# Scratch writes interleaved with the GpSimd gather stream of the edge phase

A Trainium2 kernel in raw Bass, reviewed for correctness before it was run.

## The reference

~~~python
import numpy as np
import jax
import jax.numpy as jnp
def _softmax(x, axis=-1):
    return jax.nn.softmax(x, axis=axis)
def _gelu(x):
    return jax.nn.gelu(x, approximate=True)
def _silu(x):
    return jax.nn.silu(x)
def _sigmoid(x):
    return jax.nn.sigmoid(x)
def _layernorm(x, axis=-1, eps=1e-05):
    m = jnp.mean(x, axis=axis, keepdims=True)
    v = jnp.var(x, axis=axis, keepdims=True)
    return (x - m) / jnp.sqrt(v + eps)
def _scatter_add(tgt, idx, src, axis=0):
    return tgt.at[idx].add(src)
def _segment_sum(src, seg, n):
    return jax.ops.segment_sum(src, seg, n)
kernel_name = 'mk_gps_d1_gnn_r8_47cd07'
def setup_inputs(seed: int=0):
    np.random.seed(seed)
    _w = jnp.asarray
    def _rec_inputs():
        import jax
        import jax.numpy as jnp
        _gk = jax.random.key(seed)
        x = -0.0003713 + 1 * jax.random.normal(jax.random.fold_in(_gk, 1), (6250, 256), jnp.float32)
        _s = jax.random.randint(jax.random.fold_in(_gk, 2), (50000,), 0, 6250, jnp.int32)
        _d = jax.random.randint(jax.random.fold_in(_gk, 3), (50000,), 0, 6250, jnp.int32)
        _loop = jnp.arange(6250, dtype=jnp.int32)
        src = jnp.concatenate([_s, _d, _loop])
        dst = jnp.concatenate([_d, _s, _loop])
        _o = jnp.argsort(dst, stable=True)
        src = src[_o]
        dst = dst[_o]
        edge_attr_256 = -8.16379e-05 + 0.999858 * jax.random.normal(jax.random.fold_in(_gk, 12), (106250, 256), jnp.float32)
        return (x, src, dst, edge_attr_256)
    x, src, dst, edge_attr_256 = _rec_inputs()
    def _L0_gnn_setup():
        import jax, jax.numpy as jnp
        import numpy as np
        N_SRC = 6250
        N_DST = 6250
        E = 50000
        D_IN = 256
        D_OUT = 256
        key = jax.random.key(seed)
        k1, k2, k3, k4, k5 = jax.random.split(key, 5)
        src_feats = jax.random.normal(k1, (N_SRC, D_IN), dtype=jnp.float32)
        edge_feats = jax.random.normal(k2, (E, D_IN), dtype=jnp.float32)
        src_idx = jax.random.randint(k3, (E,), 0, N_SRC, dtype=jnp.int32)
        dst_idx = jax.random.randint(k4, (E,), 0, N_DST, dtype=jnp.int32)
        fan_in, fan_out = (2 * D_IN, D_OUT)
        bound = np.sqrt(6.0 / (fan_in + fan_out))
        weights = jax.random.uniform(k5, (2 * D_IN, D_OUT), dtype=jnp.float32, minval=-bound, maxval=bound)
        h_bias = jnp.zeros((D_OUT,), dtype=jnp.float32)
        return {'src_feats': src_feats, 'edge_feats': edge_feats, 'src_idx': src_idx, 'dst_idx': dst_idx, 'weights': weights, 'h_bias': h_bias, 'num_dst': N_DST}
    _L0_gnn_all = _L0_gnn_setup()
    _L0_gnn_in = {k: v for k, v in _L0_gnn_all.items() if k in ('weights', 'h_bias')}
    del _L0_gnn_all
    def _L0_mix_setup():
        import jax, jax.numpy as jnp
        import numpy as np
        MIDC = 256
        HEADS = 8
        HEADC = MIDC // HEADS
        EPS = 1e-05
        def _ln(x, gamma, beta):
            mu = jnp.mean(x, axis=-1, keepdims=True)
            var = jnp.var(x, axis=-1, keepdims=True)
            return (x - mu) * jax.lax.rsqrt(var + EPS) * gamma + beta
        key = jax.random.key(seed)
        ks = jax.random.split(key, 8)
        B, HW, C = (8, 512, MIDC)
        s = 1.0 / np.sqrt(C)
        return {'x': jax.random.normal(ks[0], (B, HW, C), jnp.float32), 'w_qkv': jax.random.normal(ks[1], (C, 3 * C), jnp.float32) * s, 'b_qkv': jnp.zeros((3 * C,), jnp.float32), 'kln_g': jnp.ones((HEADC,), jnp.float32), 'kln_b': jnp.zeros((HEADC,), jnp.float32), 'vln_g': jnp.ones((HEADC,), jnp.float32), 'vln_b': jnp.zeros((HEADC,), jnp.float32), 'w1': jax.random.normal(ks[2], (C, C), jnp.float32) * s, 'b1': jnp.zeros((C,), jnp.float32), 'w2': jax.random.normal(ks[3], (C, C), jnp.float32) * s, 'b2': jnp.zeros((C,), jnp.float32)}
    _L0_mix_all = _L0_mix_setup()
    _L0_mix_in = {k: v for k, v in _L0_mix_all.items() if k in ('w_qkv', 'b_qkv', 'kln_g', 'kln_b', 'vln_g', 'vln_b', 'w1', 'b1', 'w2', 'b2')}
    del _L0_mix_all
    def _L0_ffn_setup():
        import math
        import jax, jax.numpy as jnp
        import numpy as np
        CAPACITY_FACTOR = 1.25
        TOP_K = 2
        LN_EPS = 1e-05
        def _layer_norm(x, gamma, beta):
            mu = jnp.mean(x, axis=-1, keepdims=True)
            var = jnp.var(x, axis=-1, keepdims=True)
            return (x - mu) * jax.lax.rsqrt(var + LN_EPS) * gamma + beta
        key = jax.random.key(seed)
        ks = jax.random.split(key, 4)
        B, S, D, F, E = (8, 512, 256, 512, 8)
        x = jax.random.normal(ks[0], (B, S, D), dtype=jnp.float32)
        Wr = jax.random.normal(ks[1], (D, E), dtype=jnp.float32) / np.sqrt(D)
        br = jnp.zeros((E,), jnp.float32)
        W1 = jax.random.normal(ks[2], (E, D, F), dtype=jnp.float32) / np.sqrt(D)
        b1 = jnp.zeros((E, F), jnp.float32)
        W2 = jax.random.normal(ks[3], (E, F, D), dtype=jnp.float32) / np.sqrt(F)
        b2 = jnp.zeros((E, D), jnp.float32)
        gamma = jnp.ones((D,), jnp.float32)
        beta = jnp.zeros((D,), jnp.float32)
        return {'x': x, 'Wr': Wr, 'br': br, 'W1': W1, 'b1': b1, 'W2': W2, 'b2': b2, 'gamma': gamma, 'beta': beta}
    _L0_ffn_all = _L0_ffn_setup()
    _L0_ffn_in = {k: v for k, v in _L0_ffn_all.items() if k in ('Wr', 'br', 'W1', 'b1', 'W2', 'b2', 'gamma', 'beta')}
    del _L0_ffn_all
    return {'x': x, 'src': src, 'dst': dst, 'edge_attr_256': edge_attr_256, 'L0_gnn_weights': _L0_gnn_in['weights'], 'L0_gnn_h_bias': _L0_gnn_in['h_bias'], 'L0_mix_w_qkv': _L0_mix_in['w_qkv'], 'L0_mix_b_qkv': _L0_mix_in['b_qkv'], 'L0_mix_kln_g': _L0_mix_in['kln_g'], 'L0_mix_kln_b': _L0_mix_in['kln_b'], 'L0_mix_vln_g': _L0_mix_in['vln_g'], 'L0_mix_vln_b': _L0_mix_in['vln_b'], 'L0_mix_w1': _L0_mix_in['w1'], 'L0_mix_b1': _L0_mix_in['b1'], 'L0_mix_w2': _L0_mix_in['w2'], 'L0_mix_b2': _L0_mix_in['b2'], 'L0_ffn_Wr': _L0_ffn_in['Wr'], 'L0_ffn_br': _L0_ffn_in['br'], 'L0_ffn_W1': _L0_ffn_in['W1'], 'L0_ffn_b1': _L0_ffn_in['b1'], 'L0_ffn_W2': _L0_ffn_in['W2'], 'L0_ffn_b2': _L0_ffn_in['b2'], 'L0_ffn_gamma': _L0_ffn_in['gamma'], 'L0_ffn_beta': _L0_ffn_in['beta']}
def reference(x, src, dst, edge_attr_256, L0_gnn_weights, L0_gnn_h_bias, L0_mix_w_qkv, L0_mix_b_qkv, L0_mix_kln_g, L0_mix_kln_b, L0_mix_vln_g, L0_mix_vln_b, L0_mix_w1, L0_mix_b1, L0_mix_w2, L0_mix_b2, L0_ffn_Wr, L0_ffn_br, L0_ffn_W1, L0_ffn_b1, L0_ffn_W2, L0_ffn_b2, L0_ffn_gamma, L0_ffn_beta):
    import jax
    import jax.numpy as jnp
    def _L0_gnn_ref(src_feats, edge_feats, src_idx, dst_idx, weights, h_bias, num_dst):
        import jax, jax.numpy as jnp
        import numpy as np
        N_SRC = 6250
        N_DST = 6250
        E = 50000
        D_IN = 256
        D_OUT = 256
        d = src_feats.shape[1]
        m = src_feats[src_idx] @ weights[:d] + edge_feats @ weights[d:]
        deg = jax.ops.segment_sum(jnp.ones((m.shape[0],), jnp.float32), dst_idx, num_segments=num_dst)
        norm = jnp.where(deg > 0, jax.lax.rsqrt(jnp.maximum(deg, 1.0)), 0.0)
        h = jax.ops.segment_sum(m * norm[dst_idx][:, None], dst_idx, num_segments=num_dst)
        return h + h_bias
    def _L0_mix_ref(x, w_qkv, b_qkv, kln_g, kln_b, vln_g, vln_b, w1, b1, w2, b2):
        import jax, jax.numpy as jnp
        import numpy as np
        MIDC = 256
        HEADS = 8
        HEADC = MIDC // HEADS
        EPS = 1e-05
        def _ln(x, gamma, beta):
            mu = jnp.mean(x, axis=-1, keepdims=True)
            var = jnp.var(x, axis=-1, keepdims=True)
            return (x - mu) * jax.lax.rsqrt(var + EPS) * gamma + beta
        B, HW, C = x.shape
        bias = x
        qkv = (x @ w_qkv + b_qkv).reshape(B, HW, HEADS, 3 * HEADC)
        qkv = qkv.transpose(0, 2, 1, 3)
        q, k, v = jnp.split(qkv, 3, axis=-1)
        k = _ln(k, kln_g, kln_b)
        v = _ln(v, vln_g, vln_b)
        kv = jnp.einsum('bhnd,bhne->bhde', k, v) / HW
        out = jnp.einsum('bhnd,bhde->bhne', q, kv)
        out = out.transpose(0, 2, 1, 3).reshape(B, HW, C)
        ret = out + bias
        h = jax.nn.gelu(ret @ w1 + b1, approximate=False)
        return h @ w2 + b2 + bias
    def _L0_ffn_ref(x, Wr, br, W1, b1, W2, b2, gamma, beta):
        import math
        import jax, jax.numpy as jnp
        import numpy as np
        CAPACITY_FACTOR = 1.25
        TOP_K = 2
        LN_EPS = 1e-05
        def _layer_norm(x, gamma, beta):
            mu = jnp.mean(x, axis=-1, keepdims=True)
            var = jnp.var(x, axis=-1, keepdims=True)
            return (x - mu) * jax.lax.rsqrt(var + LN_EPS) * gamma + beta
        B, S, D = x.shape
        E = Wr.shape[1]
        N = B * S
        K = TOP_K
        logits = jnp.mean(x, axis=1) @ Wr + br
        routing_weights = jax.nn.softmax(logits, axis=-1)
        capacity = float(math.ceil(N * CAPACITY_FACTOR / E))
        expected_loads = routing_weights.sum(axis=0) * (N / B)
        scale = jnp.where(expected_loads > capacity, capacity / expected_loads, 1.0)
        routing_weights = jax.nn.softmax(routing_weights * scale, axis=-1)
        rw_tok = jnp.broadcast_to(routing_weights[:, None, :], (B, S, E)).reshape(N, E)
        top_w, top_i = jax.lax.top_k(rw_tok, K)
        top_w = jax.nn.softmax(top_w, axis=-1)
        xf = x.reshape(N, D)
        h = jax.nn.gelu(jnp.einsum('nd,edf->enf', xf, W1) + b1[:, None, :], approximate=False)
        y = jnp.einsum('enf,efd->end', h, W2) + b2[:, None, :]
        w_dense = jnp.zeros((N, E), x.dtype).at[jnp.arange(N)[:, None], top_i].add(top_w)
        out = jnp.einsum('ne,end->nd', w_dense, y).reshape(B, S, D)
        out = _layer_norm(out + x, gamma, beta)
        return out
    xn = _layernorm(x, axis=-1)
    x = x + _L0_gnn_ref(xn, edge_attr_256, src, dst, L0_gnn_weights, L0_gnn_h_bias, 6250) + _L0_mix_ref(xn[None], L0_mix_w_qkv, L0_mix_b_qkv, L0_mix_kln_g, L0_mix_kln_b, L0_mix_vln_g, L0_mix_vln_b, L0_mix_w1, L0_mix_b1, L0_mix_w2, L0_mix_b2)[0]
    x = x + _L0_ffn_ref(_layernorm(x, axis=-1)[None], L0_ffn_Wr, L0_ffn_br, L0_ffn_W1, L0_ffn_b1, L0_ffn_W2, L0_ffn_b2, L0_ffn_gamma, L0_ffn_beta)[0]
    return x
_drawn_inputs = setup_inputs
def setup_inputs(seed=0):
    import zlib
    import numpy as np
    out = dict(_drawn_inputs(seed))
    spreads = {'L0_gnn_h_bias': (0.0, 0.1),
     'L0_mix_b_qkv': (0.0, 0.297),
     'L0_mix_kln_g': (1.0, 0.6),
     'L0_mix_kln_b': (0.0, 0.502),
     'L0_mix_vln_g': (1.0, 0.6),
     'L0_mix_vln_b': (0.0, 0.452),
     'L0_mix_b1': (0.0, 0.293),
     'L0_mix_b2': (0.0, 0.1),
     'L0_ffn_br': (0.0, 0.1),
     'L0_ffn_b1': (0.0, 0.634),
     'L0_ffn_b2': (0.0, 0.427),
     'L0_ffn_gamma': (1.0, 0.2),
     'L0_ffn_beta': (0.0, 0.271)}
    factors = {}
    for name, (base, spread) in spreads.items():
        noise = np.random.default_rng([zlib.crc32(name.encode()), seed]).standard_normal(out[name].shape)
        drawn = base * np.exp(spread * noise) if base else spread * noise
        out[name] = jnp.asarray(drawn.astype(out[name].dtype))
    for name, factor in factors.items():
        out[name] = (out[name] * factor).astype(out[name].dtype)
    return out
~~~

## The kernel before

This version passed the check below.

Parts that the change does not touch are left out, as marked.

~~~python
from contextlib import ExitStack
import concourse.bass as bass
from concourse import mybir
ALU = mybir.AluOpType
ACT = mybir.ActivationFunctionType
AX = mybir.AxisListType.X
F32 = mybir.dt.float32
F32R = mybir.dt.float32r
I32 = mybir.dt.int32
U32 = mybir.dt.uint32
ds = bass.ds
P = 128
N = 6250
D = 256
E = 106250
KC = D // P
TN = 125
NT = N // TN
CN = 2 * TN
NC = NT // 2
CW = 256
W = 32
ST = P // W
TS = 3
SE = P * TS
GT = ST * TS
GE = P * GT
FS = E // SE
FULL = FS * SE
FRESH = E - FULL
NS = FS + 1
NG = -(-NS // ST)
NQ = NG * TS
COLS = NS * TS
assert (NG - 1) * ST + 1 == NS
RS = 6
RC = 4
RN = RC * CN
PLANES = 2 * KC + 1
PASSES = NT
HEADS = 8
HC = D // HEADS
GR = 2 * HEADS
EX = 8
F = 512
FC = 2 * F // P
EPS = 1e-5
CAPACITY = float(-(-N * 5 // (4 * EX)))
BLK = 10
BLK_DVE = 2
RAW = RS
NB = NT // BLK
XN = 2
XC = 6
KV0 = 2
FOLD = KV0 + 2 * NT + 4
DONE = [min(NG, -(-(((c + 1) * CN * E) // (N * SE) + 4) // ST)) for c in range(NC)]
FIRST = -(-(FOLD + 10) // TS)
FIN = []
for c in range(NC):
    FIN.append(max(DONE[c] + 2, FIN[-1] + 1 if c else 0, FIRST + 1 - (-6 * c // 5)))
MIX = []
for c in range(NC):
    MIX.append(max(TS * FIRST - 3 + TS * 6 * c // 5, TS * (FIN[c - XC] + 5) if c >= XC else 0))
STEPS = FIN[-1] + 4
assert MIX[0] >= FOLD + 7 and all(m <= TS * g - 3 for m, g in zip(MIX, FIN)) and len(set(MIX)) == NC
EMPTIED = [sum(d + 1 <= g for d in DONE) for g in range(NG)]
assert len(set(DONE)) == NC and all(EMPTIED[g] >= sum(d <= g for d in DONE[:-1]) - 1 for g in range(NG))
MASKED = 1.0e6
def wait_past(eng, semaphore, value):
    if not (isinstance(value, int) and value <= 0):
        eng.wait_ge(semaphore, value)
def gps_layer(nc, x, src_l, dst_l, edges, wgnn, hbias, wkv_l, wq_t, bkv_l, bq_l, kln_g, kln_b, vln_g, vln_b,
              w1, b1_l, w2, b2, wr, br, fw1, fb1_l, fw2, fb2, gamma, beta, out):
    ctx = ExitStack()
    with ctx:
        def alloc(stack):
            return lambda name, shape, dt=F32: stack.enter_context(nc.sbuf_tensor(name, shape, dt))
        def sem(name):
            return ctx.enter_context(nc.semaphore(name))
        table = nc.dram_tensor("xn_table", [N, D], F32, kind="Internal").ap()
        base_d = nc.dram_tensor("base_rows", [N, D], F32, kind="Internal").ap()
        xt_d = nc.dram_tensor("xt_cols", [NC, P, KC * CN], F32, kind="Internal").ap()
        sb = alloc(ctx)
        ident = sb("ident", [P, P])
        ones = sb("ones", [P, P])
        r2 = sb("r2", [TN, NT])
        nmr2 = sb("nmr2", [TN, NT])
        x2 = sb("x2", [TN, NT, D])
        half = sb("half", [TN, BLK])
        ok_i = sb("ok_i", [1, 1], I32)
        wr_sb = sb("wr_sb", [P, KC, EX])
        mean_c = sb("mean_c", [P, KC])
        mean_p = sb("mean_p", [P, KC, NC])
        rt = sb("rt", [1, 16, EX])
        rs = sb("rs", [1, 16])
        top_i = sb("top_i", [1, EX], U32)
        sums = ExitStack()
        sbs = alloc(sums)
        acc = sbs("acc", [P, PLANES, RN + W])
        edge_phase = ExitStack()
        sbe = alloc(edge_phase)
        ring = sbe("ring", [P, RS, ST, 2 * D])
        s32 = sbe("s32", [P, 3, GT, W])
        pair = sbe("pair", [P, ST, W])
        counts = sbe("counts", [P, 2, P], F32R)
        ones_r = sbe("ones_r", [P, P], F32R)
        iota = sbe("iota", [P, P])
        rel = sbe("rel", [P, COLS])
        src_sb = sbe("src_sb", [P, COLS], I32)
        idx = sbe("idx", [P, GT], I32)
        bwide = sbe("bwide", [P, NS])
        brow = sbe("brow", [1, NS], I32)
        okc = sbe("okc", [P, 8])
        nrm = sbe("nrm", [P, CN])
        nrmc = sbe("nrmc", [P, 1])
        st6n = sbe("st6n", [TN, 2, 6])
        mvn = sbe("mvn", [TN, 2, 2])
        ven = sbe("ven", [TN, 2])
        sdn = sbe("sdn", [TN, 2])
        fl = sbe("fl", [P, 2 * D])
        fl_t = sbe("fl_t", [P, 4, P])
        wg = sbe("wg", [P, 4, D])
        lns = sbe("lns", [P, 4, HC])
        lncol = sbe("lncol", [P, 1])
        bq = sbe("bq", [P, KC])
        b1c = sbe("b1c", [P, KC])
        bm = sbe("bm", [P, KC])
        brows = sbe("brows", [TN, D])
        block_mask = sbe("block_mask", [P, P])
        kv_t = sbe("kv_t", [P, KC, P])
        xch = sbe("xch", [TN, XC, 2, D])
        xnr = sbe("xnr", [TN, XN, 2, D])
        xle = sbe("xle", [TN, 2, D])
        xte = sbe("xte", [P, 2, KC, CN])
        xt = sbe("xt", [P, 2, KC, CN])
        st6 = sbe("st6", [TN, BLK, 6])
        mvs = sbe("mvs", [TN, 2, BLK, 2])
        ve = sbe("ve", [TN, 2, BLK])
        sdx = sbe("sdx", [TN, 2, BLK])
        st6g = sbe("st6g", [P, RAW * ST, 6])
        mvg = sbe("mvg", [P, RAW * ST, 2])
        veg = sbe("veg", [P, RAW * ST])
        sdg = sbe("sdg", [P, RAW * ST])
        rg = sbe("rg", [P, RAW * ST])
        nmrg = sbe("nmrg", [P, RAW * ST])
        r1 = sbe("r1", [TN, NT])
        nmr1 = sbe("nmr1", [TN, NT])
        tab_in = sbe("tab_in", [1, 3])
        zcol0 = sbe("zcol0", [P, 1])
        wq_sb = sbe("wq_sb", [P, KC, D])
        w1_sb = sbe("w1_sb", [P, KC, D])
        p_sb = sbe("p_sb", [P, KC, D])
        kv_part = ExitStack()
        sbk = alloc(kv_part)
        ksum = sbk("ksum", [TN, 2 * D])
        wstage = sbk("wstage", [P, KC, 2 * D])
        bkv = sbk("bkv", [TN, 2 * D])
        xc = sbk("xc", [TN, 2 * D])
        kvn = sbk("kvn", [TN, 2, 2 * D])
        lnst = sbk("lnst", [TN, 4, GR])
        hrows = sbk("hrows", [TN, D])
        iota_i = sbk("iota_i", [P, P], I32)
        wmean = sbk("wmean", [P, KC * GR])
        kv_part.close()
        mix_part = ExitStack()
        sbm = alloc(mix_part)
        w2_sb = sbm("w2_sb", [P, KC, D])
        hm = sbm("hm", [P, KC, CN])
        mix_part.close()
        edge_phase.close()
        sums.close()
        sbx = alloc(ctx)
        xtl = sbx("xtl", [P, 2, KC, CN])
        fw1_st = sbx("fw1_st", [P, 2, KC, F])
        fw2_st = sbx("fw2_st", [P, 2, FC // 2, D])
        fw1_hi = sbx("fw1_hi", [P, KC, 2 * F], F32R)
        fw1_lo = sbx("fw1_lo", [P, KC, 2 * F], F32R)
        fw2_hi = sbx("fw2_hi", [P, FC, D], F32R)
        fw2_lo = sbx("fw2_lo", [P, FC, D], F32R)
        fb1c = sbx("fb1c", [P, FC])
        fb2r = sbx("fb2r", [1, 2, D])
        grow = sbx("grow", [TN, D])
        berow = sbx("berow", [TN, D])
        b2w = sbx("b2w", [TN, D])
        wts = sbx("wts", [P, 2])
        xl = sbx("xl", [TN, 2, 2, D])
        xf_hi = sbx("xf_hi", [P, KC, CW], F32R)
        xf_lo = sbx("xf_lo", [P, KC, CW], F32R)
        h32 = sbx("h32", [P, FC, CW])
        h_hi = sbx("h_hi", [P, 2, FC, CW], F32R)
        h_lo = sbx("h_lo", [P, 2, FC, CW], F32R)
        xlb = sbx("xlb", [TN, 2, 2, D])
        xb = sbx("xb", [TN, 2, 2, D])
        o_sb = sbx("o_sb", [TN, 2, 2, D])
        res = sbx("res", [TN, 2, 2, D])
        st6x = sbx("st6x", [TN, 2, 6])
        mvx = sbx("mvx", [TN, 2, 2])
        vex = sbx("vex", [TN, 2, 2])
        nmx = sbx("nmx", [TN, 2, 2])
        rx = sbx("rx", [TN, 2, 2])
        bnx = sbx("bnx", [TN, 2, 2])
        bank = [ctx.enter_context(nc.psum_tensor(f"bank{b}", [P, 512], F32)) for b in range(2)]
        ps_t = ctx.enter_context(nc.psum_tensor("ps_t", [P, 1024], F32))
        bank += [ps_t[:, 0:512], ps_t[:, 512:1024]]
        bank += [ctx.enter_context(nc.psum_tensor(f"bank{b}", [P, 512], F32)) for b in range(4, 8)]
        ps_seg = [bank[0], bank[1]]
        ps_y, ps_f, ps_xt, ps_kv, ps_acc = bank[3:8]
        DEG = P
        sum_row = kvn[0:1, :, :].rearrange("p a (b d) -> p (a b) d", d=D)
        x_all = x2
        floor = fl[0:1, 0:NS]
        laps = kvn[:, :, :].rearrange("p a d -> p (a d)")[0:1, 0:2 * NS].rearrange("p (a s) -> p a s", a=2)
        planes = ps_t[:, 0:PLANES * P].rearrange("p (c n) -> p c n", c=PLANES)
        ring_flat = ring[:, :, :, :].rearrange("p r s d -> p (r s d)")
        dst_i = wg[:, :, :].rearrange("p c n -> p (c n)")[:, 0:COLS].bitcast(I32)
        rel_tmp = wstage[:, :, :].rearrange("p c n -> p (c n)")[:, 0:COLS]
        rel_s = rel[:, :].rearrange("p (s k) -> p s k", k=TS)
        ge32 = ring_flat[:, 0:GT * D].rearrange("p (k d) -> p k d", d=D)
        gx32 = ring_flat[:, GT * D:2 * GT * D].rearrange("p (k d) -> p k d", d=D)
        ghot = ring_flat[:, 2 * GT * D:2 * GT * D + GT * P].rearrange("p (k n) -> p k n", n=P)
        def wide(ap, n, m):
            return ap.unsqueeze(2).broadcast_to([ap.shape[0], n, m])
        s_dst, s_src, s_wkv, s_par = (sem(f"s_{n}") for n in ("dst", "src", "wkv", "par"))
        s_w2, s_rw, s_fb = s_wkv, s_src, s_par
        W2, ROUTER, FFN_ROWS = 16 * 2 + 16, 16 + 32, 16 * 11 + 16 * 6
        s_load = [sem(f"s_load{b}") for b in range(NB)]
        s_x = s_load
        s_st, s_mv, s_vx0, s_sx0, s_rc0, s_r1, s_xn, s_xnp, s_tab, s_zero = (sem(f"s_{n}") for n in (
            "st", "mv", "vx0", "sx0", "rc0", "r1", "xn", "xnp", "tab", "zero"))
        s_gst, s_gmv, s_gve, s_gsd, s_grc, s_gr, s_raw = (sem(f"s_{n}") for n in ("gst", "gmv", "gve", "gsd", "grc", "gr", "raw"))
        s_id, s_const, s_iota, s_mask, s_d, s_dp, s_rel, s_wprep, s_ok, s_lap = (sem(f"s_{n}") for n in (
            "id", "const", "iota", "mask", "d", "dp", "rel", "wprep", "ok", "lap"))
        s_e, s_gat = ([sem(f"s_{n}{u}") for u in range(RS)] for n in ("e", "gat"))
        s_hot, s_pr, s_cnt, s_seg, s_fl, s_tp, s_acc = (sem(f"s_{n}") for n in ("hot", "pr", "cnt", "seg", "fl", "tp", "acc"))
        s_xm = [sem(f"s_xm{u}") for u in range(XN)]
        s_row = [sem(f"s_row{u}") for u in range(XC)]
        s_xt, s_xev, s_kvp, s_xc, s_sq, s_ve, s_sd, s_kd, s_kvn, s_ks, s_kva = (
            sem(f"s_{n}") for n in ("xt", "xev", "kvp", "xc", "sq", "ve", "sd", "kd", "kvn", "ks", "kva"))
        s_c, s_cp, s_cs = (sem(f"s_{n}") for n in ("c", "cp", "cs"))
        s_hp, s_hg, s_mp, s_b1, s_bs = (sem(f"s_{n}") for n in ("hp", "hg", "mp", "b1", "bs"))
        s_sums, s_br = (sem(f"s_{n}") for n in ("sums", "br"))
        s_ge, s_gi, s_gg, s_gv, s_gp, s_pa, s_pp, s_pv, s_carry = (sem(f"s_{n}") for n in (
            "ge", "gi", "gg", "gv", "gp", "pa", "pp", "pv", "carry"))
        s_prj, s_park, s_emp, s_spill, s_scale, s_pn, s_ps, s_sqd, s_nrm, s_x2, s_fs, s_fv, s_sdn, s_nrm2, s_r2, s_ne, s_tr, s_xe = (sem(f"s_{n}") for n in (
            "prj", "park", "emp", "spill", "scale", "pn", "ps", "sqd", "nrm", "x2", "fs", "fv", "sdn", "nrm2", "r2", "ne", "tr", "xe"))
        s_te = [sem(f"s_te{u}") for u in range(2)]
        s_rd, s_rp, s_ra, s_rm, s_top = (sem(f"s_{n}") for n in ("rd", "rp", "ra", "rm", "top"))
        s_fw1, s_fw2 = s_load[0:2], s_load[2:4]
        FW = 32 + 16
        s_b2w, s_w1h, s_w1l, s_w2s, s_w2h, s_w2l, s_bp = (sem(f"s_{n}") for n in (
            "b2w", "w1h", "w1l", "w2s", "w2h", "w2l", "bp"))
        s_xl2, s_xlb, s_xb, s_g2, s_od, s_rn, s_res, s_out = ([sem(f"s_{n}{u}") for u in range(2)] for n in (
            "xl2", "xlb", "xb", "g2", "od", "rn", "res", "out"))
        s_tl = [sem(f"s_tl{u}") for u in range(2)]
        s_xfh, s_xfl, s_g1, s_gel, s_hh, s_hl, s_xs, s_vx, s_rx, s_bnx, s_rg = (sem(f"s_{n}") for n in (
            "xfh", "xfl", "g1", "gel", "hh", "hl", "xs", "vx", "rx", "bnx", "rg"))
        block = ctx.enter_context(nc.Block())
        TABLE_DONE = 32 * NB
        def strips(t):
            return range(ST) if t < NG - 1 else range(1)
        def column(t, j, i):
            return (t * ST + j) * TS + i
        def arrived(q):
            u = q % RS
            return 16 * sum(len(strips(p // TS)) for p in range(u, q + 1, RS))
        def loaded(q):
            return 16 * (q // RS + 1)
        def strips_before(t):
            return ST * t
        def kv_at(q, lag):
            n, r = divmod(q - KV0 - lag, 2)
# ... lines 273 to 296 left out
        PER_PASS = (NG - 1) * GT + TS
        GE_PASS = 16 * (NG - 1) + 32
# ... lines 299 to 320 left out
                    step(i * 2 + u, u, i)
            for c in range(NC - 3, NC):
                step(c, c % 2, c // 2)
        @block.sync
        def _(sp):
            by_node = lambda a: a.rearrange("(p t) d -> p t d", t=NT)
            sp.dma_start(src_sb[:, :], src_l).then_inc(s_src, 16)
            sp.dma_start(dst_i, dst_l).then_inc(s_dst, 16)
            for b in range(NB):
                for a, z in ((0, 112), (112, TN)):
                    sp.dma_start(x_all[a:z, b * BLK:(b + 1) * BLK, :], by_node(x)[a:z, b * BLK:(b + 1) * BLK, :]).then_inc(s_x[b], 16)
            for b in range(NB):
                sp.wait_ge(s_xn, (BLK - BLK_DVE) * (b + 1))
                sp.wait_ge(s_xnp, BLK_DVE * (b + 1))
                for a, z in ((0, 112), (112, TN)):
                    sp.dma_start(by_node(table)[a:z, b * BLK:(b + 1) * BLK, :], x_all[a:z, b * BLK:(b + 1) * BLK, :]).then_inc(s_tab, 16)
            def edge_load(q):
                t, i = divmod(q, TS)
                u = q % RS
                wait_past(sp, s_seg, q - RS + 1)
                if t < NG - 1:
                    rows = edges[t * GE:(t + 1) * GE, :].rearrange("(j p k) d -> p j k d", p=P, k=TS)[:, :, i, :]
                    sp.dma_start(ring[:, u, :, D:2 * D], rows).then_inc(s_e[u], 16)
                else:
                    rows = edges[FULL + i:E:TS, :]
                    sp.dma_start(ring[0:rows.shape[0], u, 0, D:2 * D], rows).then_inc(s_e[u], 16)
            def mix_load(c):
                pair = lambda a: a[c * CN:(c + 1) * CN, :].rearrange("(t p) d -> p t d", p=TN)
                if c >= XN:
                    sp.wait_ge(s_xt, NT + c - XN + 1)
                    sp.wait_ge(s_b1, 2 * (c - XN) + 1)
                sp.dma_start(xnr[:, c % XN, :, :], pair(table)).then_inc(s_xm[c % XN], 16)
                if c >= XC:
                    sp.wait_ge(s_row[xslot(c)], stored(c - XC))
                    sp.wait_ge(s_x2, c - XC + 1)
                sp.dma_start(xch[:, xslot(c), :, :], pair(x)).then_inc(s_row[xslot(c)], 16)
            for q in range(RAW):
                edge_load(q)
            sp.wait_ge(s_rel, 1)
            sp.dma_start(wstage[:, :, :], wkv_l.rearrange("(c p) d -> p c d", p=P)).then_inc(s_wkv, 16)
            sp.dma_start(bkv[:, :], bkv_l.partition_broadcast(TN)).then_inc(s_wkv, 16)
            for j, row in enumerate((kln_g, vln_g, kln_b, vln_b)):
                sp.dma_start(lns[:, j, :], row.partition_broadcast(P)).then_inc(s_par, 16)
            sp.dma_start(wg[:, :, :], wgnn.rearrange("(c p) d -> p c d", p=P)).then_inc(s_par, 16)
            sp.dma_start(wq_sb[:, :, :], wq_t.rearrange("(c p) d -> p c d", p=P)).then_inc(s_par, 16)
            sp.dma_start(bq[:, :], bq_l).then_inc(s_par, 16)
            sp.dma_start(w1_sb[:, :, :], w1.rearrange("(c p) d -> p c d", p=P)).then_inc(s_par, 16)
            sp.dma_start(b1c[:, :], b1_l).then_inc(s_par, 16)
            sp.dma_start(brows[:, :], b2.partition_broadcast(TN)).then_inc(s_par, 16)
            sp.dma_start(hrows[:, :], hbias.partition_broadcast(TN)).then_inc(s_par, 16)
            sp.dma_start(wr_sb[:, :, :], wr.rearrange("(c p) e -> p c e", p=P)).then_inc(s_rw, 16)
            sp.dma_start(rt[0:1, 0, :], br.partition_broadcast(1)).then_inc(s_rw, 16)
            sp.wait_ge(s_tab, TABLE_DONE)
            for q in range(TS * STEPS):
                if RAW <= q < NQ:
                    edge_load(q)
                if q == FOLD:
                    sp.wait_ge(s_kva, NT)
                    sp.dma_start(w2_sb[:, :, :], w2.rearrange("(c p) d -> p c d", p=P)).then_inc(s_w2, 16)
                if mix_at(q, 0) is not None:
                    mix_load(mix_at(q, 0))
            def group(it, k, g, width):
                sp.wait_ge(s_gp, it + 1)
                if width == GT:
                    sp.dma_start(ge32[:, :, :].rearrange("p (j i) d -> p j (i d)", i=TS),
                                 edges[ds(g * GE, GE), :].rearrange("(j p i) d -> p j (i d)", p=P, i=TS)).then_inc(s_ge, 16)
                else:
                    whole = FRESH // TS
                    sp.dma_start(ge32[0:whole, 0:TS, :].rearrange("p i d -> p (i d)"),
                                 edges[FULL:FULL + whole * TS, :].rearrange("(p i) d -> p (i d)", i=TS)).then_inc(s_ge, 16)
                    sp.dma_start(ge32[whole:whole + 1, 0:FRESH - whole * TS, :], edges[FULL + whole * TS:E, :].unsqueeze(0)).then_inc(s_ge, 16)
            def again(n):
                c = n - NC
                sp.wait_ge(s_xe, n)
                sp.wait_ge(s_row[xslot(n)], stored(n) - 16)
                sp.dma_start(xch[:, xslot(n), :, :], base_d[c * CN:(c + 1) * CN, :].rearrange("(t p) d -> p t d", p=TN)).then_inc(s_row[xslot(n)], 16)
                if n == 2 * NC - 1:
                    for c in range(NC):
                        sp.wait_ge(s_row[xslot(c)], stored(NC + c))
                    for u in range(2):
                        sp.wait_ge(s_te[u], 16 * len(range(u, 2 * NC, 2)))
            general(sp, group, after=again)
            sp.wait_ge(s_sums, 1)
            def fetch_turned(c):
                sp.wait_ge(s_te[c % 2], 16 * (c // 2 + 1))
                wait_past(sp, s_xfl, c - 1)
                sp.dma_start(xtl[:, c % 2, :, :], xt_d[c, :, :].rearrange("p (o n) -> p o n", o=KC)).then_inc(s_tl[c % 2], 16)
            fetch_turned(0)
            for c in range(NC - XC, NC):
                sp.wait_ge(s_row[xslot(c)], stored(c))
            for u in range(2):
                sp.wait_ge(s_te[u], 16 * len(range(u, NC, 2)))
            fetch_turned(1)
            sp.wait_ge(s_top, 1)
            chosen = [sp.value_load(top_i[0:1, j:j + 1], min_val=0, max_val=EX - 1) for j in range(2)]
            for j, e in enumerate(chosen):
                sp.dma_start(fw1_st[:, j, :, :], fw1[ds(e, 1), :, :].rearrange("e (c p) f -> p (e c) f", p=P)).then_inc(s_fw1[j], 16)
            for j, e in enumerate(chosen):
                sp.dma_start(fb1c[:, j * (FC // 2):(j + 1) * (FC // 2)],
                             fb1_l[ds(e, 1), :, :].rearrange("e p f -> p (e f)")).then_inc(s_fb, 16)
                sp.dma_start(fb2r[0:1, j, :], fb2[ds(e, 1), :]).then_inc(s_fb, 16)
            for j, e in enumerate(chosen):
                sp.dma_start(fw2_st[:, j, :, :], fw2[ds(e, 1), :, :].rearrange("e (f p) d -> p (e f) d", p=P)).then_inc(s_fw2[j], 16)
            sp.dma_start(grow[:, :], gamma.partition_broadcast(TN)).then_inc(s_fb, 16)
            sp.dma_start(berow[:, :], beta.partition_broadcast(TN)).then_inc(s_fb, 16)
            def store(c):
                rows = out[c * CN:(c + 1) * CN, :].rearrange("(t p) d -> p t d", p=TN)
                sp.wait_ge(s_res[c % 2], c // 2 + 1)
                sp.dma_start(rows, res[:, c % 2, :, :]).then_inc(s_out[c % 2], 16)
            fetch_turned(2)
            for c in range(NC):
                if c + 3 < NC:
                    fetch_turned(c + 3)
                store(c)
            sp.wait_ge(s_out[0], 16 * (NC - NC // 2))
            sp.wait_ge(s_out[1], 16 * (NC // 2))
        @block.gpsimd
        def _(pool):
            pool.memset(ident[:, :], 0.0).then_inc(s_id, 1)
            pool.memset(zcol0[:, :], 0.0).then_inc(s_const, 1)
            pool.memset(ones[:, :], 1.0).then_inc(s_const, 1)
            pool.wait_ge(s_id, 1)
            pool.affine_select(out=ident[:, :], in_=ident[:, :], compare_op=ALU.not_equal, fill=1.0, base=0,
                               pattern=[[-1, P]], channel_multiplier=1).then_inc(s_id, 1)
            pool.memset(ones_r[:, :].bitcast(F32), 1.0).then_inc(s_const, 1)
            pool.memset(half[:, :], -0.5).then_inc(s_const, 1)
            pool.memset(tab_in[:, :], 1.0).then_inc(s_const, 1)
            pool.iota(iota_i[:, :], [[1, P]], base=0, channel_multiplier=0).then_inc(s_iota, 1)
            pool.memset(block_mask[:, :], 0.0).then_inc(s_mask, 1)
            pool.wait_ge(s_mask, 1)
            for j in range(P // HC):
                pool.memset(block_mask[j * HC:(j + 1) * HC, j * HC:(j + 1) * HC], 1.0 / N).then_inc(s_mask, 1)
            pool.wait_ge(s_mask, 1 + P // HC)
            pool.memset(xt[:, :, :, :], 0.0).then_inc(s_const, 1)
            edges_of = [0] + [min(ST * d, NS) for d in DONE[:-1]] + [NS]
            for c in range(NC):
                pool.memset(floor[0:1, edges_of[c]:edges_of[c + 1]], float(CN * c)).then_inc(s_const, 1)
            def gather(to, index, done, rows=table):
                pool.indirect_dma_start(
                    out=to, out_offset=None, in_=rows,
                    in_offset=bass.IndirectOffsetOnAxis(ap=index, axis=0),
                ).then_inc(done, 16)
            pool.wait_ge(s_src, 16)
            for q in range(RAW):
                t, i = divmod(q, TS)
                for j in range(ST):
                    c = column(t, j, i)
                    gather(ring[:, q, j, 0:D], src_sb[:, c:c + 1], s_gat[q], x)
            pool.wait_ge(s_tab, TABLE_DONE)
            for q in range(RAW, NQ):
                t, i = divmod(q, TS)
                wait_past(pool, s_seg, q - RS + 1)
                for j in strips(t):
                    c = column(t, j, i)
                    gather(ring[:, q % RS, j, 0:D], src_sb[:, c:c + 1], s_gat[q % RS])
            def group(it, k, g, width):
                pool.wait_ge(s_gp, it + 1)
                pool.sem_inc(s_carry, 1)
                pool.tensor_copy(idx[:, 0:width], src_sb[:, ds(g * GT, width)]).then_inc(s_gi, 1)
                pool.wait_ge(s_gi, it + 1)
                pool.sem_inc(s_carry, 1)
                for c in range(width):
                    gather(gx32[:, c, :], idx[:, c:c + 1], s_gg)
            def end(k):
                pool.wait_ge(s_gp, (k + 1) * NG + 1)
                pool.sem_inc(s_carry, 1)
                pool.inc_swdge_sem([s_gg], [16 * PER_PASS], mode="sub")
            general(pool, group, end=end)
            pool.wait_ge(s_sums, 1)
            pool.wait_ge(s_top, 1)
            pool.wait_ge(s_b2w, 1)
            pool.wait_ge(s_fb, FFN_ROWS)
            def residual(c, u, i):
                pool.wait_ge(s_xl2[u], i * 2 + 2)
                wait_past(pool, s_od[u], i)
                pool.tensor_tensor(xlb[:, u, :, :], xl[:, u, :, :], b2w[:, :].unsqueeze(1).broadcast_to([TN, 2, D]),
                                   ALU.add).then_inc(s_xlb[u], 1)
            def step(c, u, i):
                if not (isinstance(c, int) and c + 1 >= NC):
                    residual(c + 1, 1 - u, i + u)
                wait_past(pool, s_res[u], i)
                pool.tensor_tensor(xb[:, u, :, :], x2[:, ds(c * 2, 2), :], berow[:, :].unsqueeze(1).broadcast_to([TN, 2, D]),
                                   ALU.add).then_inc(s_xb[u], 1)
                pool.wait_ge(s_vx, c * 2 + 2)
                wait_past(pool, s_bnx, c)
                pool.tensor_tensor(rx[:, u, :], vex[:, u, :], half[:, 0:2], ALU.pow).then_inc(s_rx, 1)
                pool.wait_ge(s_rx, c + 1)
                pool.tensor_tensor(bnx[:, u, :], nmx[:, u, :], rx[:, u, :], ALU.mult).then_inc(s_bnx, 1)
            residual(0, 0, 0)
            chunks(pool, step)
        @block.scalar
        def _(act):
            def copy(o, i):
                return nc.scalar.activation(o, i, ACT.Copy)
            def empty(a, z):
                return copy(acc[:, :, a:z], zcol0[:, :].unsqueeze(2).broadcast_to([P, PLANES, z - a]))
            act.wait_ge(s_const, 1)
            empty(0, RN + W).then_inc(s_zero, 1)
            act.wait_ge(s_const, 6 + NC)
            nc.scalar.activation(tab_in[:, 1:2], tab_in[:, 0:1], ACT.Sqrt)
            def block_roots(b):
                act.wait_ge(s_vx0, b + 1)
                nc.scalar.activation(sdx[:, b % 2, :], ve[:, b % 2, :], ACT.Sqrt).then_inc(s_sx0, 1)
            block_roots(0)
            for b in range(NB):
                act.wait_ge(s_r1, b + 1)
                for j in range(BLK - BLK_DVE):
                    t = b * BLK + j
                    if j == BLK - BLK_DVE - 1 and b + 1 < NB:
                        block_roots(b + 1)
                    nc.scalar.activation(x_all[:, t, :], x_all[:, t, :], ACT.Identity, bias=nmr1[:, t:t + 1],
                                         scale=r1[:, t:t + 1]).then_inc(s_xn, 1)
            for h in range(2):
                tiles = slice(h * RAW * ST // 2, (h + 1) * RAW * ST // 2)
                act.wait_ge(s_gve, h + 1)
                nc.scalar.activation(sdg[:, tiles], veg[:, tiles], ACT.Sqrt).then_inc(s_gsd, 1)
                act.wait_ge(s_gr, h + 1)
                for k in range(tiles.start, tiles.stop):
                    q, j = divmod(k, ST)
                    nc.scalar.activation(ring[:, q, j, 0:D], ring[:, q, j, 0:D], ACT.Identity, bias=nmrg[:, k:k + 1],
                                         scale=rg[:, k:k + 1]).then_inc(s_raw, 1)
            def evict(t):
                act.wait_ge(s_seg, TS * (t + 1))
                wait_past(act, s_tp, t)
                copy(fl[:, :], ps_seg[t % 2][:, :]).then_inc(s_fl, 1)
            def degree_roots(c):
                act.wait_ge(s_nrm, 2 * c + 1)
                nc.scalar.activation(nrm[:, :], nrm[:, :], ACT.Sqrt).then_inc(s_sqd, 1)
            def park(c):
                act.wait_ge(s_prj, c + 1)
                act.wait_ge(s_xt, 2 * c + 2)
                if c == 0:
                    act.wait_ge(s_tab, TABLE_DONE)
                copy(x2[:, 2 * c:2 * c + 2, :], ps_f[0:TN, :].rearrange("p (t d) -> p t d", t=2)).then_inc(s_park, 1)
            def refill(c):
                act.wait_ge(s_prj, c + 1)
                empty(ring_columns(c), ring_columns(c) + CN).then_inc(s_emp, 1)
            def turned(n, width):
                act.wait_ge(s_xt, n + 1)
                if n < NT + 2:
                    wait_past(act, s_kvp, n - 1)
                else:
                    act.wait_ge(s_hp, n - NT - 1)
                copy(xt[:, n % 2, :, 0:width], ps_xt[:, 0:KC * width].rearrange("p (c n) -> p c n", c=KC)).then_inc(s_xev, 1)
            def squares(n):
                act.wait_ge(s_xc, n + 1)
                wait_past(act, s_kva, n - 1)
                nc.scalar.activation(kvn[:, n % 2, :], xc[:, :], ACT.Square).then_inc(s_sq, 1)
            def deviations(n):
                act.wait_ge(s_ve, n + 1)
                nc.scalar.activation(lnst[:, 2, :], lnst[:, 1, :], ACT.Sqrt).then_inc(s_sd, 1)
            def mix_weights():
                nc.scalar.activation(tab_in[:, 2:3], tab_in[:, 0:1], ACT.Gelu)
            def gelus(c):
                act.wait_ge(s_hp, c + 1)
                wait_past(act, s_mp, c)
                for f in range(KC):
                    gelu = nc.scalar.activation(hm[:, f, :], ps_kv[:, f * CW:f * CW + CN], ACT.Gelu, bias=bm[:, f:f + 1])
                gelu.then_inc(s_hg, 1)
            def store_base(c):
                act.wait_ge(s_bs, c + 1)
                act.dma_start(base_d[c * CN:(c + 1) * CN, :].rearrange("(t p) d -> p t d", p=TN),
                              xch[:, xslot(c), :, :]).then_inc(s_row[xslot(c)], 16)
            def row_roots(n):
                act.wait_ge(s_fv, n + 1)
                nc.scalar.activation(sdn[:, :], ven[:, :], ACT.Sqrt).then_inc(s_sdn, 1)
            def norm_rows(n):
                c = n % NC
                act.wait_ge(s_r2, n + 1)
                wait_past(act, s_tr, n)
                for j in range(2):
                    normed = nc.scalar.activation(xle[:, j, :], x2[:, 2 * c + j, :], ACT.Identity, bias=nmr2[:, 2 * c + j:2 * c + j + 1],
                                                  scale=r2[:, 2 * c + j:2 * c + j + 1])
                normed.then_inc(s_ne, 1)
            def keep_turned(n):
                c = n % NC
                act.wait_ge(s_tr, n + 1)
                wait_past(act, s_te[n % 2], 16 * (n // 2))
                for o in range(KC):
                    kept = nc.scalar.activation(xte[:, n % 2, o, :], ps_xt[:, o * CN:(o + 1) * CN], ACT.Copy, accum_out=mean_p[:, o, c:c + 1])
                kept.then_inc(s_xe, 1)
                act.wait_ge(s_xe, n + 1)
                act.dma_start(xt_d[c, :, :].rearrange("p (o n) -> p o n", o=KC), xte[:, n % 2, :, :]).then_inc(s_te[n % 2], 16)
            for q in range(TS * STEPS):
                t, i = divmod(q, TS)
                if i == 0 and 1 <= t <= NG:
                    evict(t - 1)
                if i == 0 and done_at(t, 1) is not None:
                    degree_roots(done_at(t, 1))
                if i == 0 and done_at(t, 2) is not None:
                    park(done_at(t, 2))
                    refill(done_at(t, 2))
                if i == 0 and fin_at(t, 3) is not None:
                    keep_turned(fin_at(t, 3))
                if i == 1 and fin_at(t, 2) is not None:
                    norm_rows(fin_at(t, 2))
                if kv_at(q, 2) is not None:
                    squares(kv_at(q, 2))
                if kv_at(q, 0) is not None:
                    turned(kv_at(q, 0), TN)
                if kv_at(q, 3) is not None:
                    deviations(kv_at(q, 3))
                if q == FOLD + 6:
                    mix_weights()
                if mix_at(q, 2) is not None:
                    gelus(mix_at(q, 2))
                if mix_at(q, 0) is not None:
                    turned(NT + mix_at(q, 0), CN)
                if mix_at(q, 5) is not None:
                    store_base(mix_at(q, 5))
                if i == 2 and fin_at(t, 1) is not None:
# ... lines 632 to 1345 left out
_ARGS = (("x", "x"), ("src_l", None), ("dst_l", None), ("edges", "edge_attr_256"), ("wgnn", "L0_gnn_weights"),
# ... lines 1347 to 1351 left out
def kernel(**inputs):
# ... lines 1353 to 1372 left out
    for name, source in _ARGS:
        a = np.ascontiguousarray(laid[name] if source is None else np.asarray(inputs[source]))
        arrays[name] = a
        args.append(nc.dram_tensor(name, a.shape, mybir.dt.from_np(a.dtype), kind="ExternalInput").ap())
    out = nc.dram_tensor("out", (N, D), F32, kind="ExternalOutput").ap()
# ... lines 1378 to 1381 left out
~~~

## The change

The change puts a small GpSimd `memset` after each indirect gather in the main edge loop, so that descriptor generation for successive gathers is spaced by a short engine instruction. The write goes to a new `[P, 1]` scratch tensor, `spacer`, that nothing reads. Gather order, indices, ring slots and semaphore totals stay as they were, so results should not change.

~~~diff
--- before.py
+++ after.py
@@ -113,8 +113,9 @@
         brow = sbe("brow", [1, NS], I32)
         okc = sbe("okc", [P, 8])
         nrm = sbe("nrm", [P, CN])
         nrmc = sbe("nrmc", [P, 1])
+        spacer = sbe("spacer", [P, 1])
         st6n = sbe("st6n", [TN, 2, 6])
         mvn = sbe("mvn", [TN, 2, 2])
         ven = sbe("ven", [TN, 2])
         sdn = sbe("sdn", [TN, 2])
@@ -472,8 +473,9 @@
                 wait_past(pool, s_seg, q - RS + 1)
                 for j in strips(t):
                     c = column(t, j, i)
                     gather(ring[:, q % RS, j, 0:D], src_sb[:, c:c + 1], s_gat[q % RS])
+                    pool.memset(spacer[:, :], 0.0)
             def group(it, k, g, width):
                 pool.wait_ge(s_gp, it + 1)
                 pool.sem_inc(s_carry, 1)
                 pool.tensor_copy(idx[:, 0:width], src_sb[:, ds(g * GT, width)]).then_inc(s_gi, 1)
~~~

## The check

The check is the build for the chip, then a run in the instruction-level simulator with its race detector on. The run must end, and the outputs must be finite and agree with the reference within bounds. The ways it can end:

A. it passes
B. a data race: two accesses to the same memory (SBUF, PSUM or DRAM) that nothing orders, a PSUM bank conflict among them
C. a semaphore race: a wait that different increments can meet, or an increment or clear that is not ordered with a wait and can change what the wait sees
D. deadlock or hang: instructions wait on each other for ever, whether the build finds the cycle, the simulator stops, or the run times out
E. NaN or inf turns up in an output or on the way
F. wrong values: finite, but they differ from the reference by more than the check allows
G. a read of memory that was never written or still holds another tile's data, or an access out of bounds
H. the build refuses the kernel: no space, an operand or instruction that the hardware rules do not allow, or a check of the builder such as low-precision accumulation
I. the chip stops the program with an error

## The review, before the run

**Scope.** The change adds one tensor, `spacer = sbe("spacer", [P, 1])`, and one instruction, `pool.memset(spacer[:, :], 0.0)`. The memset has no `then_inc`, and no wait stands in front of it. Values can change only if the tensor moves or overlaps something live.

**Trip count.** FS = 276, NS = 277, NG = 70 and NQ = 210. The loop runs q = 6..209. Slots 6..206 have four strips and slots 207..209 have one, which gives 201·4 + 3 = 807 memsets of the same four bytes per partition.

**Write after write on `spacer` (least trusted place).** Inside one q the order is gather, memset, gather, memset, and so on.
- The gather's increment goes to `s_gat[q % RS]`, and Pool never waits on it between strips.
- The only wait in the loop is `wait_past(pool, s_seg, q - RS + 1)`, once per slot. It is met by PE's progress on gathered data and says nothing about a memset finishing.
- So strips j and j+1 of one slot write the same bytes with no completion edge between them.

On silicon each Q7 core rewrites its own 16 partitions with the same zero, so the value cannot go wrong. Program order is still not a completion edge. The Trainium skill's "GPSIMD Engine Reference" says that an instruction's completion gates waiters on its semaphore and does not hold back the next Pool instruction.

The kernel's own habits agree:
- `block_mask` is cleared with `.then_inc(s_mask, 1)`, and Pool waits on `s_mask` before its overlapping sub-block memsets.
- `rx` is rewritten only after `wait_past(pool, s_bnx, c)`, a wait on Pool's own semaphore.
- The two throwaway ACT results in `tab_in` go to different columns.

A detector that wants a semaphore between conflicting same-engine accesses would report the second memset at q = 6. If it takes in-order completion as ordering same-engine writes, this suspicion goes away. The code shown does not settle which rule holds.

**Reuse of the address after the edge phase.** Summing declared sizes without padding, `spacer` sits near byte 140456 of each partition. The later `sbx` layout puts `h_hi` at about 128244..144628, so the scratch lies inside `h_hi[:, 1, ...]`. The last memset follows the last gather, so `s_gat`, `s_seg` and `s_sums` do not cover it. On the normal path the next visible Pool increment is `s_xlb[0]` in `residual(0, 0, 0)`. Whether the first write of `h_hi[:, 1]` is downstream of that increment lies in code left out. This is a second, weaker race candidate.

**Checked and found safe**
- Space: the deepest stack, with `kv_part` open, is about 202.8 KB per partition. The Trainium skill's "SBUF — State Buffer" page gives about 208 KiB usable, so four more bytes, or a padded slot, fit.
- Shift of later tensors: four bytes keeps fp32 alignment, and by these sums no later `sbx` tensor gains a new overlapping edge-phase tensor.
- Ring reuse: gathers still wait on `s_seg`, and their slots and index columns are unchanged.
- Semaphores: the memset touches none, so `arrived(q)` still counts 16 per strip, and `s_gg` with its `inc_swdge_sem` subtraction is untouched.
- Deadlock: the memset waits on nothing and only delays Pool. Every consumer waits on counts.
- Legality: a GpSimd fp32 memset of `[P, 1]` in SBUF is the same form as `zcol0`.
- Uninitialised reads, NaN and numerics: `spacer` is never read, and no arithmetic changed.

**Weighing.** Output values are almost surely right. The open question is whether 807 unsignalled writes to one location count as ordered. The kernel's consistent same-engine waits suggest that they do not.

A 0.35, B 0.58, C 0.01, D 0.01, E 0.005, F 0.01, G 0.01, H 0.02, I 0.005

Forecast: B

## The result

The version failed with a data race.

~~~text
RaceCondition: Single-core race (core 0)
WRITE(spacer) without proper synchronization with prior op WRITE(spacer) which is Pool instruction #70, but this WRITE is only synchronized with Pool instructions through #44.
Prior Instruction I-1113 :  PL Memset out=[dt.float32@spacer_set:[[1, 128], [1, 1]]] mode=Const constant=0 
Current Instruction I-1117 :  PL Memset out=[dt.float32@spacer_set:[[1, 128], [1, 1]]] mode=Const constant=0 
~~~

## The repair

A later version passed the same check. Against the failing version:

~~~diff
--- before.py
+++ after.py
@@ -108,19 +108,19 @@
         iota = sbe("iota", [P, P])
         rel = sbe("rel", [P, COLS])
         src_sb = sbe("src_sb", [P, COLS], I32)
         idx = sbe("idx", [P, GT], I32)
         bwide = sbe("bwide", [P, NS])
         brow = sbe("brow", [1, NS], I32)
         okc = sbe("okc", [P, 8])
         nrm = sbe("nrm", [P, CN])
         nrmc = sbe("nrmc", [P, 1])
-        spacer = sbe("spacer", [P, 1])
+        spacer = sbe("spacer", [P, COLS])
         st6n = sbe("st6n", [TN, 2, 6])
         mvn = sbe("mvn", [TN, 2, 2])
         ven = sbe("ven", [TN, 2])
         sdn = sbe("sdn", [TN, 2])
         fl = sbe("fl", [P, 2 * D])
         fl_t = sbe("fl_t", [P, 4, P])
         wg = sbe("wg", [P, 4, D])
         lns = sbe("lns", [P, 4, HC])
         lncol = sbe("lncol", [P, 1])
@@ -468,19 +468,19 @@
                     c = column(t, j, i)
                     gather(ring[:, q, j, 0:D], src_sb[:, c:c + 1], s_gat[q], x)
             pool.wait_ge(s_tab, TABLE_DONE)
             for q in range(RAW, NQ):
                 t, i = divmod(q, TS)
                 wait_past(pool, s_seg, q - RS + 1)
                 for j in strips(t):
                     c = column(t, j, i)
                     gather(ring[:, q % RS, j, 0:D], src_sb[:, c:c + 1], s_gat[q % RS])
-                    pool.memset(spacer[:, :], 0.0)
+                    pool.memset(spacer[:, c:c + 1], 0.0)
             def group(it, k, g, width):
                 pool.wait_ge(s_gp, it + 1)
                 pool.sem_inc(s_carry, 1)
                 pool.tensor_copy(idx[:, 0:width], src_sb[:, ds(g * GT, width)]).then_inc(s_gi, 1)
                 pool.wait_ge(s_gi, it + 1)
                 pool.sem_inc(s_carry, 1)
                 for c in range(width):
                     gather(gx32[:, c, :], idx[:, c:c + 1], s_gg)
             def end(k):
~~~

## Which parts matter

Each of these was run through the same check:

- only the part of the repair at lines 117 to 117 (from `spacer = sbe("spacer", [P, 1])`) of the failing version: failed with a data race, as before
- only the part of the repair at lines 477 to 477 (from `pool.memset(spacer[:, :], 0.0)`) of the failing version: was refused by the build ("IndexError: slice (Some(24), Some(25), None) for dimension 1 is out of range [0, 1] for [128, 1] /   line 1380, in kernel: gps_layer(nc, *args, out) /   line 438, in gps_layer: @block.gpsimd")

## Why

**The fault.** The change put `pool.memset(spacer[:, :], 0.0)` inside `for j in strips(t):`, on a tensor declared `spacer = sbe("spacer", [P, 1])`. Every trip therefore writes the same four bytes in each of 128 partitions.

Between two strips of one slot Pool issues only a gather. That gather increments `s_gat[q % RS]`, which Pool does not wait on in this loop. The loop's one wait, `wait_past(pool, s_seg, q - RS + 1)`, comes once per slot and follows other engines' use of the gathered rows. Two writes of the same bytes are thus related by Pool's program order alone. The detector does not count that order as synchronization, and it reports WRITE against prior WRITE on `spacer`.

**The numbers.** The message says the prior write is Pool instruction #70, and that the later one is synchronized only through #44. The gap of 26 fits a plain count:
- The first loop issues RAW·ST = 6·4 = 24 gathers.
- The main loop then issues the gather of q = 6, strip 0, and its memset, which makes 26.

On that count #44 is the last `floor` memset. ACT waits for it with `act.wait_ge(s_const, 6 + NC)`, and the order reaches Pool through `s_xn` and `s_tab`. The prior write is then the first spacer memset, and the current one belongs to strip 1 of q = 6. This assumes that each gather counts once and that waits do not count. Counted from one in that way within the printed Pool block, the two memsets are the 39th and the 65th, so it also assumes five earlier Pool instructions that are not shown. It is an inference from the printed numbers.

**The repair.** It has two lines, and both are needed.
- `spacer = sbe("spacer", [P, COLS])` makes 831 columns. Run alone it failed with a data race as before, because `spacer[:, :]` still writes the whole tensor each time.
- `pool.memset(spacer[:, c:c + 1], 0.0)` gives each trip its own column. Run alone it was refused: the first column is (2·4 + 0)·3 + 0 = 24, which matches `slice (Some(24), Some(25), None)` against a width of 1.

Together they remove the conflict. `c` is distinct for each (t, j, i), and it runs from 24 up to 276·3 + 2 = 830, inside 831. No byte is written twice by this loop. The repair adds no ordering, but none is needed between disjoint writes, so it is a cure of the race and not a hidden one. It costs 831·4 = 3324 bytes per partition in place of 4, and the build accepted that.

An alternative would keep one column, attach a semaphore to each memset and wait for it before the next. That is not run, and it would make Pool wait for each memset before issuing the next one.

**Not settled.** The review's second candidate was reuse of spacer's address by `h_hi` after the edge phase. The report does not mention it, and the passing repair shows no such race in its own layout. Nothing shown tests it for the four-byte tensor, nor whether the spacing helps speed.

## On a chip

Harm on a chip is unlikely, and the objection is mainly the checker's. By the Trainium skill's "GPSIMD Engine Reference", each Q7 core serves its own 16 partitions and begins the next instruction after finishing its share; the code writes the same zero every time, and none of the code printed reads `spacer`. No chip run is shown.

## The review in hindsight

The review forecast B and named the cause. The deciding step was its look at what stands between strips: "The only wait in the loop is `wait_past(pool, s_seg, q - RS + 1)`, once per slot", together with the missing `then_inc`. It also named the second memset at q = 6 as the likely report, which the gap between #44 and #70 supports.

The remaining doubt, 0.35 on A, was whether the detector takes Pool's program order as ordering. One of the three precedents is weaker than presented. `wait_past(pool, s_bnx, c)` holds a rewrite of `rx` until an earlier instruction has read it, which is a write after a read and not two bare writes. The `block_mask` waits are the closest precedent, since there a full clear and partial writes overlap. The `tab_in` columns point to the same answer as the repair, with throwaway results kept in separate places.

## What to carry to other kernels

When a dummy or scratch write is added inside a loop, treat its target as a real buffer: two GpSimd writes of the same bytes need a semaphore edge or an explicit drain between them for this detector, or they must go to different bytes. A value that never changes, and a tensor that nothing reads, do not exempt the write from the race detector. If the cure is a column per trip, check that the tensor's width and the index change together, and count the first and last index against the width.

